# A change to a kernel

A Trainium2 kernel in raw Bass. Each change is traced through the code before it is run; then its result is given, and at the end why.

## The inputs

From the reference program:

~~~python
kernel_name = 'mk_flamingo_gated_d1_seqx_r2_5986d2'
~~~

The reference program's inputs, by name, type and shape:

~~~text
x: float32 [4, 1024, 512]
ctx_1024: float32 [4, 1024, 512]
mask_BxS2_bk0: bool [4, 1024]
g_xattn: float32 [1]
g_ffn: float32 [1]
L0_xattn_rms_scale: float32 [512]
L0_xattn_q_w: float32 [4, 512, 128]
L0_xattn_kv_w: float32 [2, 1, 512, 128]
L0_xattn_out_w: float32 [4, 128, 512]
L0_ffn_router_w: float32 [8, 512]
L0_ffn_lora_down: float32 [8, 16, 512]
L0_ffn_lora_up: float32 [8, 512, 16]
~~~

## The kernel

This version passes the check below. Parts that the changes do not touch are left out, as marked.

~~~python
from contextlib import ExitStack
import numpy as np
import concourse.bass as bass
from concourse import mybir
F32 = mybir.dt.float32
F32R = mybir.dt.float32r
U8 = mybir.dt.uint8
I32 = mybir.dt.int32
ALU = mybir.AluOpType
ACT = mybir.ActivationFunctionType
AX = mybir.AxisListType
P = 128
B, S, D = 4, 1024, 512
NH, HD = 4, 128
E, R, TOPK = 8, 16, 2
ER = E * R
KC = D // P
CH = 512
NC = S // CH
T = CH // P
GK = 256
# ... lines 22 to 25 left out
def rope_tables():
# ... lines 27 to 36 left out
    keys = np.stack([cos[:, :S], sin[:, :S]], 1)
    queries = np.stack([cos[:, S:] * scale, sin[:, S:] * scale], 1)
    return np.ascontiguousarray(queries), np.ascontiguousarray(keys)
def gated_block(nc, x, ctx_in, mask, g_xattn, g_ffn, rms_scale, q_w, kv_w, out_w, router_w,
                lora_down, lora_up, q_table, k_table, out):
    stack = ExitStack()
    with stack:
        def sb(name, shape, dt=F32):
            return stack.enter_context(nc.sbuf_tensor(name, shape, dt))
        def sem(name):
            return stack.enter_context(nc.semaphore(name))
        wq = [sb(f"wq_{p}", [P, KC, NH * HD], F32R) for p in "hl"]
        wkv = [sb(f"wkv_{p}", [P, 2, KC, HD], F32R) for p in "hl"]
# ... lines 50 to 53 left out
        qtab = sb("qtab", [P, 2, S])
# ... lines 55 to 64 left out
        xT = [sb(f"xT_{p}", [P, KC, CH], F32R) for p in "hl"]
        qT = [sb(f"qT_{p}", [P, NH, CH], F32R) for p in "hl"]
        kT = [sb(f"kT_{p}", [P, S], F32R) for p in "hl"]
        v = [sb(f"v_{p}", [P, S // P, HD], F32R) for p in "hl"]
        q_swap = sb("q_swap", [P, CH])
        q_sin = sb("q_sin", [P, CH])
        q_rot = sb("q_rot", [P, CH])
        probs = sb("probs", [P, 4 * S])
        pT = [sb(f"pT_{p}", [P, 4, CH], F32R) for p in "hl"]
# ... lines 74 to 95 left out
        bank = [stack.enter_context(nc.psum_tensor(f"bank{i}", [P, 512], F32)) for i in range(3)]
        lg = stack.enter_context(nc.psum_tensor("lg", [P, 1024], F32))
        tp = [stack.enter_context(nc.psum_tensor(f"tp{i}", [P, 512], F32)) for i in range(2)]
        enc = stack.enter_context(nc.psum_tensor("enc", [P, 512], F32))
        tbank, qbank = bank[0:2], bank[2]
        raw_q = probs[:, 0:2048].rearrange("p (h k n) -> p h k n", h=NH, k=KC)
        raw_o = norm[:, :, :]
        raw_kv = x2[:, 0:2, :].rearrange("p c (k n) -> p c k n", k=KC)
        raw_dn = x2[:, 2, :]
# ... lines 105 to 110 stand in the diff
            aux_full rms_ok rt_ok dn_w_full dn_w_hi dn_w_ok up_w_full up_w_hi up_w_ok wq_hi wq_ok wo_hi wo_ok
            wkv_hi wkv_ok flags_ok flag_step const_step
            x_in0 x_in1 ln1_bn ln1_stats ln1_scales xn_ready tx_full tx_hi tx_done ty_full ty_hi ty_done
            q_full q_swapped q_sin_ok q_cos_ok q_sum q_hi q_done
            lg_full lg_min ex_done rec_done nrm_done tp_full tp_hi tp_done pv_full pv_hi pv_done
            op_full res_done ln2_bn ln2_stats ln2_var ln2_scales y_ready aff_ready up_full fin_done stored
            rt_full rt_read rt_neg gate_step rt_exp gate_ok dn_full dn_hi dn_done
            ctx_in_s ktab_in mask_b_in bias_ok ctx_bn ctx_stats ctx_rms ctx_inv ctx_normed tc_full tc_hi tc_done
# ... lines 119 to 124 stand in the diff
        def load_flags(eng, b):
            long_path = eng.value_load(flags[0:1, bass.ds(2 * b, 1)], min_val=0, max_val=1)
# ... lines 127 to 133 left out
        class SHORT:
            nk = GK // P
            unit = 4
            blocks = 1
            bt = GK // P
            ahead = True
        class LONG:
            nk = S // P
            unit = 1
            blocks = 2
            bt = 4
            ahead = False
# ... lines 146 to 152 left out
        def _(sp):
# ... lines 154 to 161 left out
            def load_ctx(b, long_path, group):
                def body(path):
# ... lines 164 to 168 left out
                    for k in range(path.blocks):
# ... lines 170 to 173 left out
                        sp.dma_start(ctx_raw[:, 0:path.bt, :],
                                     ctx_in[bass.ds(b, 1), bass.ds(first, n), :]
                                     .rearrange("o (t p) d -> p (o t) d", p=P)).then_inc(s["ctx_in_s"], 16 * (2 // path.blocks))
# ... lines 177 to 201 left out
            def step(b, cc, first=False, last=False):
# ... lines 203 to 208 left out
                if cc == NC - 1 and not last:
                    lp_now, _ = load_flags(sp, b)
# ... lines 211 to 221 left out
        def _(pool):
# ... lines 223 to 240 left out
            def ln1(c):
                hold(pool, "ln1_stats", (c + 1) * T)
                pool.tensor_scalar(var1[:, :], mv1[:, :, 1], 1.0 + RMS_EPS, LN_EPS * RMS_EPS, ALU.mult, ALU.add)\
                    .then_inc(s["ln1_scales"], 1)
                pool.tensor_scalar(nm1[:, :], mv1[:, :, 0], -1.0, 0.0, ALU.mult, ALU.add).then_inc(s["ln1_scales"], 1)
                pool.wait_ge(s["ln1_scales"], c * 3 + 2)
                pool.tensor_tensor(rs1[:, :], var1[:, :], neg_half[:, :], ALU.pow).then_inc(s["ln1_scales"], 1)
            def xn(c, cc):
                hold(pool, "ln1_scales", c * 3 + 3)
                for t in range(T):
                    pool.tensor_scalar(norm[:, t, :], xb[cc][:, t, :], nm1[:, t:t + 1], rs1[:, t:t + 1],
                                       ALU.add, ALU.mult).then_inc(s["xn_ready"], 1)
            def ctx_norm(b, path, k):
                w = 2 // path.blocks
                t0 = k * path.bt
                at = b * 6 + k * 3
                m, var = mvc[:, t0:t0 + path.bt, 0], mvc[:, t0:t0 + path.bt, 1]
                square, total, inv = (smallc[:, t0:t0 + path.bt, i] for i in range(3))
                pool.wait_ge(s["ctx_stats"], b * 8 + (t0 + path.bt) * path.unit)
                pool.tensor_tensor(square, m, m, ALU.mult).then_inc(s["ctx_rms"], w)
                pool.wait_ge(s["ctx_rms"], at + w)
                pool.tensor_tensor(total, square, var, ALU.add).then_inc(s["ctx_rms"], w)
                hold(pool, "ctx_rms", at + 2 * w)
                pool.tensor_scalar(total, total, RMS_EPS, 1.0, ALU.add, ALU.mult).then_inc(s["ctx_rms"], w)
                pool.wait_ge(s["ctx_rms"], at + 3 * w)
                pool.tensor_tensor(inv, total, neg_half[:, 0:path.bt], ALU.pow).then_inc(s["ctx_inv"], w)
                hold(pool, "ctx_inv", b * 2 + (k + 1) * w)
                for j in range(path.bt):
                    pool.tensor_scalar(ctx_raw[:, j, :], ctx_raw[:, j, :], smallc[:, t0 + j, 2:3], 1.0,
                                       ALU.mult, ALU.mult).then_inc(s["ctx_normed"], path.unit)
            def k_sines(b, path, k):
                n = path.bt * P
                w = 2 // path.blocks
                pool.wait_ge(s["k_swapped"], b * 4 + (k + 1) * w * 2)
                pool.wait_ge(s["ktab_in"], 16 * (b * 2 + (k + 1) * w))
# ... lines 276 to 282 stand in the diff
                at = (c * T + t) * 3
                hold(pool, "ln2_stats", c * T + t + 1)
                pool.tensor_scalar(m[:, 0:1], mv2[:, t, 1:2], LN_EPS, 1.0, ALU.add, ALU.mult).then_inc(s["ln2_var"], 1)
                pool.wait_ge(s["ln2_var"], at + 1)
                pool.tensor_tensor(m[:, 1:2], m[:, 0:1], neg_half[:, 0:1], ALU.pow).then_inc(s["ln2_var"], 1)
                hold(pool, "ln2_var", at + 2)
                pool.tensor_scalar(m[:, 2:3], mv2[:, t, 0:1], -1.0, m[:, 1:2], ALU.mult, ALU.mult).then_inc(s["ln2_var"], 1)
                pool.tensor_scalar(m[:, 3:4], m[:, 1:2], t12[:, 1:2], 1.0, ALU.mult, ALU.add).then_inc(s["ln2_scales"], 1)
                hold(pool, "ln2_var", at + 3)
                pool.tensor_scalar(m[:, 4:5], m[:, 2:3], t12[:, 1:2], 1.0, ALU.mult, ALU.mult).then_inc(s["ln2_scales"], 1)
            def affine(c, t):
                hold(pool, "y_ready", c * T + t + 1)
                pool.tensor_scalar(x2[:, t, :], x2[:, t, :], small2[:, t, 3:4], small2[:, t, 4:5],
                                   ALU.mult, ALU.add).then_inc(s["aff_ready"], 1)
            def prologue():
# ... lines 298 to 304 left out
                lp, _ = load_flags(pool, 0)
# ... lines 306 to 310 left out
            def step(b, cc, first=False, last=False):
# ... lines 312 to 321 left out
                if cc == NC - 1 and not last:
                    lp, _ = load_flags(pool, b + 1)
# ... lines 324 to 326 left out
            def outputs(c, ncc, new_batch, path, last):
                if path:
                    ctx_norm(new_batch, path, 0)
# ... lines 330 to 345 stand in the diff
            pipeline(pool, step)
        @block.scalar
        def _(act):
            act.wait_ge(s["g_in"], 32)
            act.activation(t12[:, :], gates_in[:, :], ACT.Tanh).then_inc(s["tanh_ok"], 1)
            def hi(dst, src, wait, at, done, inc=1):
                act.wait_ge(s[wait], at)
                act.activation(dst, src, ACT.Copy).then_inc(s[done], inc)
            def tx_hi(n, tiles=range(T)):
                for t in tiles:
                    hi(xT[0][:, :, t * P:(t + 1) * P], tbank[t % 2][:, :].rearrange("p (k n) -> p k n", k=KC),
                       "tx_full", n * T + t + 1, "tx_hi")
            def ty_hi(c, tiles=range(T)):
                for t in tiles:
                    hi(xT[0][:, :, t * P:(t + 1) * P], tbank[t % 2][:, :].rearrange("p (k n) -> p k n", k=KC),
# ... lines 361 to 371 stand in the diff
                for qt in range(T):
                    i = h * T + qt
                    act.wait_ge(s["lg_min"], c * 16 + i + 1)
                    p = probs[:, o + qt * w:o + (qt + 1) * w]
                    act.activation(p, p, ACT.Exp, bias=lmin[:, i:i + 1], scale=-1.0,
                                   accum_out=lsum[:, i:i + 1]).then_inc(s["ex_done"], 1)
# ... lines 378 to 380 left out
            def pv_high(c, h):
                hi(eT[0][:, h, :], enc[:, :], "pv_full", c * NH + h + 1, "pv_hi")
            def y(c, t):
                act.wait_ge(s["ln2_scales"], (c * T + t) * 2 + 2)
                act.activation(norm[:, t, :], x2[:, t, :], ACT.Identity, bias=small2[:, t, 2:3],
                               scale=small2[:, t, 1:2]).then_inc(s["y_ready"], 1)
# ... lines 387 to 393 stand in the diff
                n = path.bt * P
# ... lines 395 to 408 stand in the diff
                for k in range(KC):
                    act.activation(wq[0][:, k, :].rearrange("p (h n) -> p h n", h=NH), raw_q[:, :, k, :], ACT.Copy,
# ... lines 411 to 416 left out
                for h in range(NH):
                    q_swap_halves(0, h)
                    q_high(0, h)
                act.wait_ge(s["flags_ok"], 1)
                lp, _ = load_flags(act, 0)
                def first_keys(path):
# ... lines 423 to 429 stand in the diff
                hi(wup[0][:, :], tbank[1][:, :], "up_w_full", 1, "up_w_hi")
                act.wait_ge(s["raw_w"], 32)
                for h in range(NH):
                    act.activation(wo[0][:, h, :], raw_o[:, h, :], ACT.Copy, scale=t12[:, 0:1]).then_inc(s["wo_hi"], 1)
# ... lines 434 to 436 left out
            def down_high(c):
                act.wait_ge(s["dn_full"], c + 1)
                act.activation(dT[0][:, :], tbank[1][:, :], ACT.Copy, scale=gate[:, 0:1]).then_inc(s["dn_hi"], 1)
            def attention(path, b, cc, first, last):
                c = b * NC + cc
                n = c + 1
                def exps_ahead(h):
                    if path.ahead:
                        exps(path, c, h)
                def weighted(h):
                    if not path.ahead:
                        for kt in range(path.nk):
                            tp_high(path, c, h, kt)
                    pv_high(c, h)
                    if not path.ahead and h < NH - 1:
                        exps(path, c, h + 1)
                def turned(h):
                    if path.ahead:
                        for kt in range(path.nk):
                            tp_high(path, c, h, kt)
# ... lines 457 to 459 left out
                exps_ahead(1)
                if not first:
                    ty_hi(c - 1, (2, 3))
                weighted(0)
# ... lines 464 to 519 stand in the diff
                def same_batch(path):
                    attention(path, b, cc, first, last)
# ... lines 522 to 524 left out
                if cc and not last:
                    lp2, _ = load_flags(act, b + 1)
# ... lines 527 to 532 left out
        def _(dve):
            dve.sem_inc(s["fin_done"], T)
            def lo(dst, src, high, wait, at, done, inc=1):
                dve.wait_ge(s[wait], at)
                dve.tensor_tensor(dst, src, high.bitcast(F32), ALU.subtract).then_inc(s[done], inc)
            def ln1(b, cc):
                c = b * NC + cc
                dve.wait_ge(s[f"x_in{cc}"], b * 16 + 16)
                for t in range(T):
                    dve.bn_stats(st6[:, 0, t, :], xb[cc][:, t, :]).then_inc(s["ln1_bn"], 1)
                for t in range(T):
                    hold(dve, "ln1_bn", c * T + t + 1)
                    dve.bn_aggr(mv1[:, t, :], st6[:, 0, t, :]).then_inc(s["ln1_stats"], 1)
# ... lines 546 to 549 left out
            def ty_lo(c, tiles=range(T)):
                for t in tiles:
                    lo(xT[1][:, :, t * P:(t + 1) * P], tbank[t % 2][:, :].rearrange("p (k n) -> p k n", k=KC),
                       xT[0][:, :, t * P:(t + 1) * P], "ty_hi", c * T + t + 1, "ty_done")
            def q_cos(n, ncc, h):
                i = n * NH + h
# ... lines 556 to 572 stand in the diff
                o = (h % 2) * 1024 if path.ahead else 0
                for qt in range(T):
                    i = h * T + qt
                    src = lg[:, qt * w:(qt + 1) * w] if path.ahead else lg[:, :]
                    hold(dve, "lg_full", c * 16 + (i | 1 if path.ahead else i) + 1)
                    dve.tensor_tensor_reduce(probs[:, o + qt * w:o + (qt + 1) * w], src, bias[:, 0:w], 1.0, 3.4e38,
                                             ALU.add, ALU.min, lmin[:, i:i + 1]).then_inc(s["lg_min"], 1)
            def normalize(path, c, h):
                w = path.nk * P
                o = (h % 2) * 1024 if path.ahead else 0
                dve.wait_ge(s["ex_done"], c * 16 + (h + 1) * T)
                dve.reciprocal(lrec[:, h * T:(h + 1) * T], lsum[:, h * T:(h + 1) * T]).then_inc(s["rec_done"], 1)
                dve.wait_ge(s["rec_done"], c * NH + h + 1)
                for qt in range(T):
                    p = probs[:, o + qt * w:o + (qt + 1) * w]
                    dve.tensor_scalar(p, p, lrec[:, h * T + qt:h * T + qt + 1], None, ALU.mult).then_inc(s["nrm_done"], 1)
# ... lines 589 to 594 left out
            def residual(c, cc, t, first):
                if not first:
                    dve.wait_ge(s["stored"], c * 16)
                dve.wait_ge(s["op_full"], c * T + t + 1)
                dve.tensor_tensor(x2[:, t, :], tp[t % 2][:, :], xb[cc][:, t, :], ALU.add)\
                    .then_inc(s["res_done"], 1)
            def ln2_stats(c, t):
                dve.wait_ge(s["res_done"], c * T + t + 1)
                dve.bn_stats(st6[:, 1, t, :], x2[:, t, :]).then_inc(s["ln2_bn"], 1)
                hold(dve, "ln2_bn", c * T + t + 1)
                dve.bn_aggr(mv2[:, t, :], st6[:, 1, t, :]).then_inc(s["ln2_stats"], 1)
            def ctx_stats(b, path, k):
                w = 2 // path.blocks
                dve.wait_ge(s["ctx_in_s"], 16 * (b * 2 + (k + 1) * w))
                for j in range(path.bt):
                    kt = k * path.bt + j
                    dve.bn_stats(st6[:, 2, j, :], ctx_raw[:, j, :]).then_inc(s["ctx_bn"], path.unit)
                    hold(dve, "ctx_bn", b * 8 + (kt + 1) * path.unit)
                    dve.bn_aggr(mvc[:, kt, :], st6[:, 2, j, :]).then_inc(s["ctx_stats"], path.unit)
            def mask_bias(b, path):
                m = path.nk * P
                dve.wait_ge(s["mask_b_in"], (b + 1) * 16)
                dve.tensor_scalar(bias[:, 0:m], mask_u8[:, 0:m], -FILL, FILL, ALU.mult, ALU.add)\
                    .then_inc(s["bias_ok"], 1)
# ... lines 619 to 638 stand in the diff
                dve.wait_ge(s["k_cos"], at)
                dve.wait_ge(s["k_sin"], at)
                dve.tensor_tensor(q_rot[:, 0:n], q_rot[:, 0:n], q_sin[:, 0:n], ALU.add).then_inc(s["k_sum"], w)
# ... lines 642 to 649 stand in the diff
                    n[0] += 1
                    ins.then_inc(s["gate_step"], 1)
# ... lines 652 to 655 left out
                dve.tensor_copy(l, tbank[0][:, 0:E]).then_inc(s["rt_read"], 1)
                hold(dve, "rt_read", b + 1)
                link(dve.max(rt[:, 1, :], l))
                dve.tensor_scalar(rt[:, 2, 0:1], rt[:, 1, 0:1], -1.0, None, ALU.mult).then_inc(s["rt_neg"], 1)
# ... lines 660 to 674 left out
                dve.scalar_tensor_tensor(out=gate[:, 0:1], in0=rt[:, 7, 1:2], scalar=rt[:, 7, 2:3],
                                         in1=t12[:, 1:2], op0=ALU.mult, op1=ALU.mult).then_inc(s["gate_ok"], 1)
            def down_low(gates, c):
                dve.wait_ge(s["gate_ok"], gates)
                dve.wait_ge(s["dn_hi"], c + 1)
                dve.scalar_tensor_tensor(out=dT[1][:, :], in0=tbank[1][:, :], scalar=gate[:, 0:1], in1=dT[0][:, :].bitcast(F32),
                                         op0=ALU.mult, op1=ALU.subtract).then_inc(s["dn_done"], 1)
            def final(c, t):
                dve.wait_ge(s["up_full"], c * T + t + 1)
                dve.wait_ge(s["aff_ready"], c * T + t + 1)
                dve.tensor_tensor(x2[:, t, :], tbank[t % 2][:, :], x2[:, t, :], ALU.add)\
                    .then_inc(s["fin_done"], 1)
            def split_scaled(raw, dst, high, scale, wait, at, done):
                dve.wait_ge(s[wait], at)
                dve.scalar_tensor_tensor(out=dst, in0=raw, scalar=scale, in1=high.bitcast(F32),
                                         op0=ALU.mult, op1=ALU.subtract).then_inc(s[done], 1)
# ... lines 691 to 707 left out
            def prologue():
# ... lines 709 to 712 left out
                dve.tensor_scalar(rms1[:, :], tbank[1][:, 0:KC], 1.0, None, ALU.add).then_inc(s["rms_ok"], 1)
# ... lines 714 to 726 left out
                for h in range(NH):
                    q_cos(0, 0, h)
                    q_sum(0, h)
                    q_low(0, h)
                lp, _ = load_flags(dve, 0)
                def first_keys(path):
                    for k in range(path.blocks):
# ... lines 734 to 743 stand in the diff
                for h in range(NH):
                    split_scaled(raw_o[:, h, :], wo[1][:, h, :], wo[0][:, h, :], t12[:, 0:1], "wo_hi", h + 1, "wo_ok")
            def attention(path, b, cc, first, last):
                c = b * NC + cc
# ... lines 748 to 760 stand in the diff
                            tp_low(path, c, h, kt)
# ... lines 762 to 783 stand in the diff
                    tx_lo(n)
                weighted(1)
# ... lines 786 to 839 stand in the diff
                def same_batch(path):
                    attention(path, b, cc, first, last)
# ... lines 842 to 844 left out
                if cc and not last:
                    lp2, _ = load_flags(dve, b + 1)
# ... lines 847 to 854 left out
        def _(pe):
            def product(dst, a, b, steps):
                last = None
                for i in range(steps):
                    for j, (p, q) in enumerate(((0, 0), (0, 1), (1, 0))):
                        last = pe.matmul(dst, a(p, i), b(q, i), start=(i == 0 and j == 0),
                                         stop=(i == steps - 1 and j == 2), skip_group_check=True)
                return last
# ... lines 863 to 868 left out
            def tx(n, waits):
                for t in range(T):
                    if t < 2:
                        waits(t)
                    else:
                        pe.wait_ge(s["tx_done"], n * T + t - 1)
# ... lines 875 to 884 left out
            def router(b, c):
                pe.wait_ge(s["ty_done"], c * T + 3)
                product(tbank[0][:, 0:E], lambda p, k: xT[p][:, k, 0:1].to_broadcast([P, P]),
                        lambda q, k: wrt[q][:, k, :], KC).then_inc(s["rt_full"], 1)
            def down(c):
# ... lines 890 to 909 stand in the diff
                for qt in range(T):
                    i = c * 16 + h * T + qt
                    if h or qt:
                        if path.ahead and h and qt % 2 == 0:
                            pe.wait_ge(s["lg_min"], i - T + 2)
                        elif not path.ahead:
                            pe.wait_ge(s["lg_min"], i)
                    for half in range(max(1, w // 512)):
                        n = min(w, 512)
                        dst = lg[:, qt * w:(qt + 1) * w] if path.ahead else lg[:, half * n:(half + 1) * n]
                        last = product(dst, lambda p, _: qT[p][:, h, qt * P:(qt + 1) * P],
                                       lambda q, _: kT[q][:, half * n:(half + 1) * n], 1)
                    last.then_inc(s["lg_full"], 1)
            def turn_probs(path, c, h, kt, first):
                w = path.nk * P
                o = (h % 2) * 1024 if path.ahead else 0
                at = (c * NH + h) * 8
                if path.ahead and h:
                    pe.wait_ge(s["tp_done"], at - 4 + 4 * kt)
                elif not path.ahead and kt >= 2:
                    pe.wait_ge(s["tp_done"], at + kt - 1)
                elif not path.ahead and h:
                    pe.wait_ge(s["tp_done"], at)
# ... lines 933 to 937 left out
                last.then_inc(s["tp_full"], path.unit)
            def weigh_values(path, c, h, kt):
                slot = (h % 2) * 2 + kt if path.ahead else kt % 4
                pe.wait_ge(s["tp_done"], (c * NH + h) * 8 + (kt + 1) * path.unit)
# ... lines 942 to 949 left out
            def attention(path, b, cc, first, last):
                c = b * NC + cc
                n = c + 1
                def others(h):
# ... lines 954 to 957 left out
                    if h == 1:
                        def waits(t):
                            if t == 0 and cc:
                                pe.wait_ge(s["rt_read"], b + 1)
                            elif t == 1 and not first:
                                pe.wait_ge(s["dn_done"], c)
                        if not first:
                            down(c - 1)
# ... lines 966 to 975 stand in the diff
                    if path.ahead:
                        if h < NH - 1:
                            logits(path, c, h + 1)
# ... lines 979 to 992 left out
            def out_proj(c, t):
                if t < 2:
                    pe.wait_ge(s["wo_ok"], NH)
                    pe.wait_ge(s["tp_done"], (c + 1) * NH * 8)
                    pe.wait_ge(s["pv_done"], (c + 1) * NH)
                else:
                    pe.wait_ge(s["res_done"], c * T + t - 1)
                product(tp[t % 2][:, :], lambda p, h: eT[p][:, h, t * P:(t + 1) * P],
                        lambda q, h: wo[q][:, h, :], NH).then_inc(s["op_full"], 1)
            def turn_ctx(b, path, k):
                for j in range(path.bt):
                    kt = k * path.bt + j
                    pe.wait_ge(s["ctx_normed"], b * 8 + (kt + 1) * path.unit)
                    if kt >= 2:
                        pe.wait_ge(s["tc_done"], b * 8 + (kt - 1) * path.unit)
                    for kk in range(KC):
                        last = turn(tbank[kt % 2][:, kk * P:(kk + 1) * P], ctx_raw[:, j, kk * P:(kk + 1) * P])
                    last.then_inc(s["tc_full"], path.unit)
            def k_proj(b, path, k, rotations):
                w = 2 // path.blocks
                n = path.bt * P
                pe.wait_ge(s["tc_done"], b * 8 + (k + 1) * path.bt * path.unit)
                if k:
# ... lines 1016 to 1029 stand in the diff
                pe.wait_ge(s["k_done"], (b + 1) * 2)
                pe.wait_ge(s["v_done"], (b + 1) * 2)
                pe.wait_ge(s["bias_ok"], b + 1)
            def outputs(c, new_batch, path, last):
                n = c + 1
                keys = path.blocks if new_batch is not None else 0
# ... lines 1036 to 1062 stand in the diff
                def same_batch(path):
                    attention(path, b, cc, first, last)
# ... lines 1065 to 1067 left out
                if cc and not last:
                    lp2, _ = load_flags(pe, b + 1)
# ... lines 1070 to 1074 left out
            pe.transpose(tbank[1][:, 0:KC], raw_rms, ident[0:KC, 0:KC]).then_inc(s["aux_full"], 1)
# ... lines 1076 to 1079 left out
            for h in range(NH):
                q_proj(0, h)
            pe.wait_ge(s["wkv_ok"], KC)
            pe.wait_ge(s["flags_ok"], 1)
            lp, _ = load_flags(pe, 0)
# ... lines 1085 to 1094 stand in the diff
            for k in range(KC):
                last = turn(tbank[0][:, k * P:(k + 1) * P], raw_dn[:, k * P:(k + 1) * P])
# ... lines 1097 to 1129 left out
~~~

## The check

Each version is built for the chip and then run in the instruction-level simulator with its race detector on. The run must end, and the outputs must be finite and agree with the reference within bounds. A version can fail by a data race, a semaphore race, a deadlock, NaN or inf, wrong values, a read of memory that it has not written, or a refusal by the build. The simulator fills memory that was never written with NaN and refuses most reads of bytes that still belong to an earlier tile.

## Change 1, to the kernel above

~~~diff
--- before.py
+++ after.py
@@ -105,6 +105,10 @@
         raw_up = x2[:, 3, :].rearrange("p (k n) -> p k n", k=KC)
         raw_router = q_swap[0:E, :]
         raw_rms = q_sin[0:KC, 0:P]
+        ctxT = [p.rearrange("p s n -> p (s n)") for p in (pT[0][:, :, :], pT[1][:, :, :])]
+        def ctx_part(p, path):
+            n = path.bt * P
+            return ctxT[p][:, 0:KC * n].rearrange("p (k n) -> p k n", k=KC)
         ctx_raw = probs[:, 2048:4096].rearrange("p (t d) -> p t d", t=4)
         mask_row = bias[0:1, :].bitcast(U8)
         names = """passed g_in raw_w raw_kv_in raw_dn_in raw_up_in raw_aux_in tab_in mask_in ident_ok const_ok tanh_ok
@@ -119,6 +123,11 @@
             k_full k_swapped k_sin k_cos k_sum k_hi k_done v_full v_hi v_done"""
         s = {n: sem("s_" + n) for n in names.split()}
         block = stack.enter_context(nc.Block())
+        def rotation(h):
+            proj = (qbank[:, :], qbank[:, :], lg[:, 0:512], lg[:, 512:1024])[h]
+            if h == 2:
+                return proj, probs[:, 0:512], probs[:, 1024:1536], probs[:, 1536:2048]
+            return proj, q_swap[:, :], q_sin[:, :], q_rot[:, :]
         def hold(eng, name, value):
             eng.wait_ge(s[name], value)
             eng.sem_inc(s["passed"], 1)
@@ -276,7 +285,8 @@
                 pool.tensor_tensor(q_sin[:, 0:n], q_swap[:, 0:n], ktab[:, 1, 0:n], ALU.mult).then_inc(s["k_sin"], w)
             def q_sine(c, cc, h):
                 pool.wait_ge(s["q_swapped"], (c * NH + h + 1) * 2)
-                pool.tensor_tensor(q_sin[:, :], q_swap[:, :], qtab[:, 1, cc * CH:(cc + 1) * CH], ALU.mult)\
+                _, swapped, sines, _ = rotation(h)
+                pool.tensor_tensor(sines, swapped, qtab[:, 1, cc * CH:(cc + 1) * CH], ALU.mult)\
                     .then_inc(s["q_sin_ok"], 1)
             def ln2(c, t):
                 m = small2[:, t, :]
@@ -330,16 +340,15 @@
                 if not last:
                     q_sine(c + 1, ncc, 2)
                 ln2(c, 0)
-                if not last:
-                    q_sine(c + 1, ncc, 3)
-                ln2(c, 1)
                 if path:
                     k_sines(new_batch, path, 0)
-                ln2(c, 2)
+                if not last:
+                    q_sine(c + 1, ncc, 3)
                 if path and path.blocks == 2:
                     ctx_norm(new_batch, path, 1)
                     k_sines(new_batch, path, 1)
-                ln2(c, 3)
+                for t in range(1, T):
+                    ln2(c, t)
                 for t in range(T):
                     affine(c, t)
             prologue()
@@ -361,11 +370,12 @@
                        "ty_full", c * T + t + 1, "ty_hi")
             def q_swap_halves(n, h):
                 act.wait_ge(s["q_full"], n * NH + h + 1)
-                act.activation(q_swap[0:64, :], qbank[64:128, :], ACT.Copy).then_inc(s["q_swapped"], 1)
-                act.activation(q_swap[64:128, :], qbank[0:64, :], ACT.Copy).then_inc(s["q_swapped"], 1)
+                proj, swapped, _, _ = rotation(h)
+                act.activation(swapped[0:64, :], proj[64:128, :], ACT.Copy).then_inc(s["q_swapped"], 1)
+                act.activation(swapped[64:128, :], proj[0:64, :], ACT.Copy).then_inc(s["q_swapped"], 1)
             def q_high(n, h):
                 act.wait_ge(s["q_sum"], n * NH + h + 1)
-                act.activation(qT[0][:, h, :], q_rot[:, :], ACT.Copy).then_inc(s["q_hi"], 1)
+                act.activation(qT[0][:, h, :], rotation(h)[3], ACT.Copy).then_inc(s["q_hi"], 1)
             def exps(path, c, h):
                 w = path.nk * P
                 o = (h % 2) * 1024 if path.ahead else 0
@@ -387,7 +397,7 @@
             def ctx_high(b, path, k):
                 for j in range(path.bt):
                     kt = k * path.bt + j
-                    hi(xT[0][:, :, j * P:(j + 1) * P], tbank[kt % 2][:, :].rearrange("p (k n) -> p k n", k=KC),
+                    hi(ctx_part(0, path)[:, :, j * P:(j + 1) * P], tbank[kt % 2][:, :].rearrange("p (k n) -> p k n", k=KC),
                        "tc_full", b * 8 + (kt + 1) * path.unit, "tc_hi", path.unit)
             def k_swap_halves(b, path, k):
                 w = 2 // path.blocks
@@ -395,14 +405,17 @@
                 act.wait_ge(s["k_full"], b * 2 + (k + 1) * w)
                 act.activation(q_swap[0:64, 0:n], qbank[64:128, 0:n], ACT.Copy).then_inc(s["k_swapped"], w)
                 act.activation(q_swap[64:128, 0:n], qbank[0:64, 0:n], ACT.Copy).then_inc(s["k_swapped"], w)
-            def kv_high(b, path, k):
+            def k_high(b, path, k):
                 w = 2 // path.blocks
                 n = path.bt * P
                 at = b * 2 + (k + 1) * w
                 act.wait_ge(s["k_sum"], at)
                 act.activation(kT[0][:, k * n:(k + 1) * n], q_rot[:, 0:n], ACT.Copy).then_inc(s["k_hi"], w)
+            def v_high(b, path, k):
+                w = 2 // path.blocks
+                n = path.bt * P
                 hi(v[0][:, k * path.bt:(k + 1) * path.bt, :], enc[:, 0:n].rearrange("p (t n) -> p t n", n=HD),
-                   "v_full", at, "v_hi", w)
+                   "v_full", b * 2 + (k + 1) * w, "v_hi", w)
             def prologue():
                 act.wait_ge(s["rms_ok"], 1)
                 act.wait_ge(s["raw_w"], 16)
@@ -423,7 +436,8 @@
                     for k in range(path.blocks):
                         ctx_high(0, path, k)
                         k_swap_halves(0, path, k)
-                        kv_high(0, path, k)
+                        k_high(0, path, k)
+                        v_high(0, path, k)
                     exps(path, 0, 0)
                 either(act, lp, first_keys)
                 hi(wdn[0][:, :, :], tbank[0][:, :].rearrange("p (k n) -> p k n", k=KC), "dn_w_full", 1, "dn_w_hi")
@@ -464,56 +478,49 @@
                 if cc and not first:
                     router_exp(b)
                 turned(1)
+                exps_ahead(2)
                 if not first:
                     act.wait_ge(s["gate_ok"], b + cc)
                     down_high(c - 1)
                 if not last:
-                    tx_hi(n, (0, 1))
-                exps_ahead(2)
-                if not last:
-                    tx_hi(n, (2, 3))
+                    tx_hi(n)
                 weighted(1)
                 turned(2)
                 exps_ahead(3)
-                if not last:
-                    q_swap_halves(n, 0)
-                    if not path.ahead:
-                        q_high(n, 0)
-                weighted(2)
-                if not last and path.ahead:
-                    q_high(n, 0)
-                turned(3)
-                if not last:
-                    q_swap_halves(n, 1)
-                    if not path.ahead:
-                        q_high(n, 1)
-                weighted(3)
-                if not last and path.ahead:
-                    q_high(n, 1)
+                for h in (0, 1):
+                    if h:
+                        turned(3)
+                    if not last:
+                        q_swap_halves(n, h)
+                        q_high(n, h)
+                    weighted(2 + h)
             def outputs(c, new_batch, path, last):
+                keys = path.blocks if new_batch is not None else 0
                 if not last:
                     q_swap_halves(c + 1, 2)
                     q_high(c + 1, 2)
-                y(c, 0)
-                if not last:
-                    q_swap_halves(c + 1, 3)
-                    q_high(c + 1, 3)
-                keys = path.blocks if new_batch is not None else 0
                 if keys:
                     ctx_high(new_batch, path, 0)
-                y(c, 1)
+                    k_swap_halves(new_batch, path, 0)
+                y(c, 0)
                 if keys:
-                    k_swap_halves(new_batch, path, 0)
-                y(c, 2)
+                    k_high(new_batch, path, 0)
+                if not last:
+                    q_swap_halves(c + 1, 3)
                 if keys:
-                    kv_high(new_batch, path, 0)
+                    v_high(new_batch, path, 0)
+                if not last:
+                    q_high(c + 1, 3)
                 if keys == 2:
                     ctx_high(new_batch, path, 1)
                     k_swap_halves(new_batch, path, 1)
-                    kv_high(new_batch, path, 1)
+                    k_high(new_batch, path, 1)
+                    v_high(new_batch, path, 1)
+                y(c, 1)
+                if not last:
+                    exps(path, c + 1, 0)
+                y(c, 2)
                 y(c, 3)
-                if not last:
-                    exps(path, c + 1, 0)
             def step(b, cc, first=False, last=False):
                 c = b * NC + cc
                 lp, _ = load_flags(act, b)
@@ -556,17 +563,19 @@
                 if not (isinstance(i, int) and i == 0):
                     dve.wait_ge(s["q_done"], i)
                 dve.wait_ge(s["q_swapped"], (i + 1) * 2)
-                dve.tensor_tensor(q_rot[:, :], qbank[:, :], qtab[:, 0, ncc * CH:(ncc + 1) * CH], ALU.mult)\
+                proj, _, _, rotated = rotation(h)
+                dve.tensor_tensor(rotated, proj, qtab[:, 0, ncc * CH:(ncc + 1) * CH], ALU.mult)\
                     .then_inc(s["q_cos_ok"], 1)
             def q_sum(n, h):
                 i = n * NH + h
                 dve.wait_ge(s["q_cos_ok"], i + 1)
                 dve.wait_ge(s["q_sin_ok"], i + 1)
-                dve.tensor_tensor(q_rot[:, :], q_rot[:, :], q_sin[:, :], ALU.add).then_inc(s["q_sum"], 1)
+                _, _, sines, rotated = rotation(h)
+                dve.tensor_tensor(rotated, rotated, sines, ALU.add).then_inc(s["q_sum"], 1)
             def q_low(n, h):
                 i = n * NH + h
                 dve.wait_ge(s["q_hi"], i + 1)
-                dve.tensor_tensor(qT[1][:, h, :], q_rot[:, :], qT[0][:, h, :].bitcast(F32), ALU.subtract)\
+                dve.tensor_tensor(qT[1][:, h, :], rotation(h)[3], qT[0][:, h, :].bitcast(F32), ALU.subtract)\
                     .then_inc(s["q_done"], 1)
             def minima(path, c, h):
                 w = path.nk * P
@@ -619,20 +628,19 @@
             def ctx_low(b, path, k):
                 for j in range(path.bt):
                     kt = k * path.bt + j
-                    lo(xT[1][:, :, j * P:(j + 1) * P], tbank[kt % 2][:, :].rearrange("p (k n) -> p k n", k=KC),
-                       xT[0][:, :, j * P:(j + 1) * P], "tc_hi", b * 8 + (kt + 1) * path.unit, "tc_done", path.unit)
+                    lo(ctx_part(1, path)[:, :, j * P:(j + 1) * P], tbank[kt % 2][:, :].rearrange("p (k n) -> p k n", k=KC),
+                       ctx_part(0, path)[:, :, j * P:(j + 1) * P], "tc_hi", b * 8 + (kt + 1) * path.unit, "tc_done", path.unit)
             def k_cos(b, path, k, rotations):
                 w = 2 // path.blocks
                 n = path.bt * P
                 at = b * 2 + (k + 1) * w
                 if k:
                     dve.wait_ge(s["k_done"], at - w)
-                else:
-                    dve.wait_ge(s["q_done"], rotations)
+                dve.wait_ge(s["q_done"], rotations)
                 dve.wait_ge(s["k_swapped"], at * 2)
                 dve.wait_ge(s["ktab_in"], 16 * at)
                 dve.tensor_tensor(q_rot[:, 0:n], qbank[:, 0:n], ktab[:, 0, 0:n], ALU.mult).then_inc(s["k_cos"], w)
-            def kv_low(b, path, k):
+            def k_low(b, path, k):
                 w = 2 // path.blocks
                 n = path.bt * P
                 at = b * 2 + (k + 1) * w
@@ -642,8 +650,11 @@
                 dve.wait_ge(s["k_hi"], at)
                 dve.tensor_tensor(kT[1][:, k * n:(k + 1) * n], q_rot[:, 0:n],
                                   kT[0][:, k * n:(k + 1) * n].bitcast(F32), ALU.subtract).then_inc(s["k_done"], w)
+            def v_low(b, path, k):
+                w = 2 // path.blocks
+                n = path.bt * P
                 lo(v[1][:, k * path.bt:(k + 1) * path.bt, :], enc[:, 0:n].rearrange("p (t n) -> p t n", n=HD),
-                   v[0][:, k * path.bt:(k + 1) * path.bt, :], "v_hi", at, "v_done", w)
+                   v[0][:, k * path.bt:(k + 1) * path.bt, :], "v_hi", b * 2 + (k + 1) * w, "v_done", w)
             def router(b):
                 n = [0]
                 def link(ins):
@@ -734,10 +745,12 @@
                         ctx_stats(0, path, k)
                         ctx_low(0, path, k)
                         k_cos(0, path, k, NH)
-                        kv_low(0, path, k)
+                        k_low(0, path, k)
+                        v_low(0, path, k)
                     dve.wait_ge(s["const_ok"], 1)
                     mask_bias(0, path)
                     minima(path, 0, 0)
+                    normalize(path, 0, 0)
                 either(dve, lp, first_keys)
                 lo(wdn[1][:, :, :], tbank[0][:, :].rearrange("p (k n) -> p k n", k=KC), wdn[0][:, :, :], "dn_w_hi", 1, "dn_w_ok")
                 lo(wup[1][:, :], tbank[1][:, :], wup[0][:, :], "up_w_hi", 1, "up_w_ok")
@@ -748,13 +761,15 @@
                 n = c + 1
                 ncc = 1 - cc
                 def turned(h):
-                    normalize(path, c, h)
                     if path.ahead:
                         for kt in range(path.nk):
                             tp_low(path, c, h, kt)
                 def minima_ahead(h):
                     if path.ahead:
                         minima(path, c, h)
+                def normalize_ahead(h):
+                    if path.ahead:
+                        normalize(path, c, h)
                 def weighted(h):
                     if not path.ahead:
                         for kt in range(path.nk):
@@ -762,22 +777,22 @@
                     pv_low(c, h)
                     if not path.ahead and h < NH - 1:
                         minima(path, c, h + 1)
-                def q_rotated(h):
-                    q_sum(n, h)
-                    q_low(n, h)
+                        normalize(path, c, h + 1)
                 turned(0)
                 if not first:
                     ty_lo(c - 1, (0, 1))
                 minima_ahead(1)
+                if not last:
+                    ln1(b + cc, ncc)
                 if not first:
                     ty_lo(c - 1, (2, 3))
-                if not last:
-                    ln1(b + cc, ncc)
+                normalize_ahead(1)
                 weighted(0)
                 if cc:
                     router(b)
                 turned(1)
                 minima_ahead(2)
+                normalize_ahead(2)
                 if not first:
                     down_low(b + cc, c - 1)
                 if not last:
@@ -786,54 +801,65 @@
                 turned(2)
                 minima_ahead(3)
                 if not first:
-                    for t in range(T):
-                        final(c - 1, t)
-                for h in (0, 1):
-                    if h:
-                        turned(3)
-                    if not last:
-                        q_cos(n, ncc, h)
-                        if not path.ahead:
-                            q_rotated(h)
-                    weighted(2 + h)
-                    if not last and path.ahead:
-                        q_rotated(h)
+                    final(c - 1, 0)
+                    final(c - 1, 1)
+                normalize_ahead(3)
+                if not last:
+                    q_cos(n, ncc, 0)
+                if not first:
+                    final(c - 1, 2)
+                    final(c - 1, 3)
+                if not last:
+                    q_sum(n, 0)
+                    q_low(n, 0)
+                weighted(2)
+                turned(3)
+                if not last:
+                    q_cos(n, ncc, 1)
+                    q_sum(n, 1)
+                    q_low(n, 1)
+                weighted(3)
             def outputs(c, cc, new_batch, path, first, last):
                 n = c + 1
                 keys = path.blocks if new_batch is not None else 0
+                def residual_stats(t):
+                    residual(c, cc, t, first)
+                    ln2_stats(c, t)
                 if keys:
                     ctx_stats(new_batch, path, 0)
                     mask_bias(new_batch, path)
                 if not last:
                     q_cos(n, 1 - cc, 2)
                     q_sum(n, 2)
-                residual(c, cc, 0, first)
-                ln2_stats(c, 0)
+                residual_stats(0)
                 if not last:
                     q_low(n, 2)
+                if keys:
+                    ctx_low(new_batch, path, 0)
+                    k_cos(new_batch, path, 0, n * NH + 3)
+                    k_low(new_batch, path, 0)
+                if not last:
+                    if keys:
+                        dve.wait_ge(s["k_done"], new_batch * 2 + 2 // keys)
                     q_cos(n, 1 - cc, 3)
                     q_sum(n, 3)
                 if keys:
-                    ctx_low(new_batch, path, 0)
-                residual(c, cc, 1, first)
-                ln2_stats(c, 1)
+                    v_low(new_batch, path, 0)
                 if not last:
                     q_low(n, 3)
-                if keys:
-                    k_cos(new_batch, path, 0, (n + 1) * NH)
-                residual(c, cc, 2, first)
-                ln2_stats(c, 2)
-                if keys:
-                    kv_low(new_batch, path, 0)
                 if keys == 2:
                     ctx_stats(new_batch, path, 1)
                     ctx_low(new_batch, path, 1)
-                    k_cos(new_batch, path, 1, None)
-                    kv_low(new_batch, path, 1)
-                residual(c, cc, 3, first)
-                ln2_stats(c, 3)
+                    k_cos(new_batch, path, 1, (n + 1) * NH)
+                    k_low(new_batch, path, 1)
+                    v_low(new_batch, path, 1)
+                residual_stats(1)
                 if not last:
                     minima(path, n, 0)
+                residual_stats(2)
+                if not last:
+                    normalize(path, n, 0)
+                residual_stats(3)
             def step(b, cc, first=False, last=False):
                 c = b * NC + cc
                 lp, _ = load_flags(dve, b)
@@ -890,20 +916,29 @@
                 pe.wait_ge(s["ty_done"], (c + 1) * T)
                 product(tbank[1][:, :], lambda p, k: wdn[p][:, k, :], lambda q, k: xT[q][:, k, :], KC)\
                     .then_inc(s["dn_full"], 1)
-            def up(c):
-                pe.wait_ge(s["dn_done"], c + 1)
-                for t in range(T):
-                    if t >= 2:
+            def up(c, tiles=range(T)):
+                for t in tiles:
+                    if t < 2:
+                        pe.wait_ge(s["dn_done"], c + 1)
+                    else:
                         pe.wait_ge(s["fin_done"], T + c * T + t - 1)
                     product(tbank[t % 2][:, :], lambda p, _: dT[p][:, t * P:(t + 1) * P],
                             lambda q, _: wup[q][:, :], 1).then_inc(s["up_full"], 1)
             def q_proj(n, h):
                 pe.wait_ge(s["tx_done"], (n + 1) * T)
-                if not (isinstance(n, int) and n == 0 and h == 0):
+                start = isinstance(n, int) and n == 0
+                if h < 2 and not (start and h == 0):
                     pe.wait_ge(s["q_swapped"], (n * NH + h) * 2)
                     pe.wait_ge(s["q_cos_ok"], n * NH + h)
-                product(qbank[:, :], lambda p, k: wq[p][:, k, h * HD:(h + 1) * HD],
+                elif h >= 2 and not start:
+                    pe.wait_ge(s["lg_min"], n * 16)
+                product(rotation(h)[0], lambda p, k: wq[p][:, k, h * HD:(h + 1) * HD],
                         lambda q, k: xT[q][:, k, :], KC).then_inc(s["q_full"], 1)
+            def first_logits(path, n):
+                pe.wait_ge(s["q_swapped"], (n + 1) * NH * 2)
+                pe.wait_ge(s["q_cos_ok"], (n + 1) * NH)
+                pe.wait_ge(s["q_done"], n * NH + 3)
+                logits(path, n, 0)
             def logits(path, c, h):
                 w = path.nk * P
                 pe.wait_ge(s["q_done"], c * NH + h + 1)
@@ -966,10 +1001,12 @@
                         if not last:
                             tx(n, waits)
                     if h == 2:
+                        if not first:
+                            up(c - 1, (0, 1))
                         if not last:
                             q_proj(n, 0)
                         if not first:
-                            up(c - 1)
+                            up(c - 1, (2, 3))
                     if h == 3 and not last:
                         q_proj(n, 1)
                 for h in range(NH):
@@ -1016,14 +1053,14 @@
                     pe.wait_ge(s["k_cos"], b * 2 + k)
                 else:
                     pe.wait_ge(s["q_cos_ok"], rotations)
-                product(qbank[:, 0:n], lambda p, kk: wkv[p][:, 0, kk, :], lambda q, kk: xT[q][:, kk, 0:n], KC)\
+                product(qbank[:, 0:n], lambda p, kk: wkv[p][:, 0, kk, :], lambda q, kk: ctx_part(q, path)[:, kk, :], KC)\
                     .then_inc(s["k_full"], w)
             def v_proj(b, path, k):
                 w = 2 // path.blocks
                 if k:
                     pe.wait_ge(s["v_done"], b * 2 + k)
                 for j in range(path.bt):
-                    last = product(enc[:, j * P:(j + 1) * P], lambda p, kk: xT[p][:, kk, j * P:(j + 1) * P],
+                    last = product(enc[:, j * P:(j + 1) * P], lambda p, kk: ctx_part(p, path)[:, kk, j * P:(j + 1) * P],
                                    lambda q, kk: wkv[q][:, 1, kk, :], KC)
                 last.then_inc(s["v_full"], w)
             def keys_there(b):
@@ -1036,27 +1073,25 @@
                 if not last:
                     q_proj(n, 2)
                 out_proj(c, 0)
-                if not last:
-                    q_proj(n, 3)
                 if keys:
                     pe.wait_ge(s["fin_done"], n * T)
                     turn_ctx(new_batch, path, 0)
-                out_proj(c, 1)
-                if keys:
-                    k_proj(new_batch, path, 0, (n + 1) * NH)
-                out_proj(c, 2)
+                    k_proj(new_batch, path, 0, n * NH + 2)
+                if not last:
+                    q_proj(n, 3)
                 if keys:
                     v_proj(new_batch, path, 0)
                 if keys == 2:
                     turn_ctx(new_batch, path, 1)
                     k_proj(new_batch, path, 1, None)
                     v_proj(new_batch, path, 1)
+                out_proj(c, 1)
+                if keys:
+                    keys_there(new_batch)
+                if not last:
+                    first_logits(path, n)
+                out_proj(c, 2)
                 out_proj(c, 3)
-                if not last:
-                    if keys:
-                        keys_there(new_batch)
-                    pe.wait_ge(s["lg_min"], (c + 1) * 16)
-                    logits(path, n, 0)
             def step(b, cc, first=False, last=False):
                 c = b * NC + cc
                 lp, _ = load_flags(pe, b)
@@ -1085,10 +1120,10 @@
             def first_keys(path):
                 for k in range(path.blocks):
                     turn_ctx(0, path, k)
-                    k_proj(0, path, k, NH)
+                    k_proj(0, path, k, 2)
                     v_proj(0, path, k)
                 keys_there(0)
-                logits(path, 0, 0)
+                first_logits(path, 0)
             either(pe, lp, first_keys)
             pe.wait_ge(s["raw_dn_in"], 16)
             pe.wait_ge(s["raw_up_in"], 16 * KC)
~~~

### Trace

1. Hunks in order.
- Names: `ctxT`/`ctx_part` view `pT` as context storage.
- `rotation(h)`: heads 0 and 1 keep `qbank`; head 2 uses `lg[:, 0:512]` with three pieces of `probs[:, 0:2048]`; head 3 uses `lg[:, 512:1024]` with `q_swap`, `q_sin`, `q_rot`.
- Pool: `q_sine` uses `rotation`; `k_sines(0)` comes before `q_sine(3)`; `ln2(1..3)` come last.
- Scalar: swap and high use `rotation`; `ctx_high` writes `pT[0]`; `kv_high` is split; attention and outputs are reordered.
- Vector: the same splits; `normalize` runs a head earlier; `ln1` precedes `ty_lo(c - 1, (2, 3))`; `final` is split in pairs; `k_cos` always waits on `q_done`; an extra `k_done` wait is added.
- PE: `up` is split; `q_proj` has new waits; `first_logits` is new; the projections read `ctx_part`; outputs are reordered.

2. Shapes. `pT` holds 4*512 = 2048 elements per partition. LONG needs KC*n = 4*512 = 2048 and SHORT 4*256 = 1024, so both fit. `pT` is F32R, as `xT` was, so the matmul operands and the `bitcast(F32)` are unchanged in kind. `lg` is 4 KiB per partition after three 2 KiB tensors, so its halves are whole banks. No allocation grows.

3. Do context writes to `pT` race with the value products? Scalar's `ctx_high` waits `tc_full`, which PE raises after `out_proj(c, 0)`, itself after `tp_done` and `pv_done` are full. The Trainium skill on TensorE states that matmuls complete in program order, so earlier reads are finished. Vector's reads of `pT[0]` are covered by `tp_done`. For LONG block 1, `turn_ctx(1)` follows `v_proj(0)` on PE, and `k_proj(0)` already waited all of block 0's `tc_done`. The next attention's `tp_high` waits a still later `tp_full`. These orders close.

4. Does head 2's use of `probs[:, 0:2048]` hit live probabilities? Scalar reaches `q_swap_halves(c + 1, 2)` after `tp_high` of head 3 waited `tp_full`, for SHORT and LONG alike, so PE's reads are over. Pool writes 1024:1536 after `q_swapped`; Vector writes 1536:2048 after the same semaphore. `ctx_raw` starts at 2048 and does not overlap. `minima(n, 0)` overwrites the area later: `q_sum(2)` waited `q_sin_ok`, and `q_low(2)` waited `q_hi`, so Pool's and Scalar's reads are finished. In the prologue the area held `raw_q`; the wait for those weights before `q_proj` is left out, but `q_full` for head 2 follows the products that read all of `wq`.

5. `lg` as projection bank. `q_proj(n, 2)` waits `lg_min` at n*16; each chunk makes 4 heads * 4 tiles = 16 increments, so the last minima of chunk n-1 are over. Head 3 writes the other bank while Scalar and Vector read head 2's, so no collision arises. `first_logits` waits `q_swapped` (n+1)*8 and `q_cos_ok` (n+1)*4, so both projections have been read before PE rewrites `lg`. For n = 0 no earlier logits have used it in the printed lines.

6. `qbank` against the keys. `k_proj` waits `q_cos_ok` n*4+2: head 1's cosine product is done, and that product had waited both swaps. Prologue: 2, the same meaning. Block 1 waits `k_cos`, whose instruction waited `k_swapped`. The next `q_proj(n, 0)` comes after `keys_there` on PE, whose `k_done` covers the last readers. This closes.

7. `q_swap`, `q_sin`, `q_rot` order with keys: head 1, key block 0, head 3, key block 1. Scalar writes the key swap after `q_high(1)`, which waited `q_sum`, hence Pool's sine. It writes head 3's swap after `k_high`, which waited `k_sum`, hence `k_sin`. Pool overwrites `q_sin` only after those swaps. Vector's `q_cos(3)` waits `k_done` at `new_batch * 2 + 2 // keys`: +2 for SHORT, whose increment is 2, and +1 for LONG. `k_cos(1)` waits `q_done` (n+1)*4, and `q_low(3)` precedes it. This closes.

8. Deadlock in outputs, LONG keys. PE: q2, out0, ctx0, k0, q3, v0, ctx1, k1, v1, out1, logits, out2, out3. Scalar: swap 2, high 2, ctx0, k swap, y0, k high, swap 3, v high, high 3, block 1, y1, exps, y2, y3. Vector: stats, q2, residual 0, low 2, ctx low, k0, q3, v low, low 3, block 1, residual 1, minima, residual 2, normalize, residual 3. Pool: norm 0, sine 2, ln2(0), k sine, sine 3, norm 1, k sine, ln2(1..3), affine.
`y(0)` needs `ln2(0)`, which needs only residual 0. `q_low(3)` follows `v_high`, and `v_full` needs nothing later. `out_proj(2)` needs residual 1, which needs only out1. `exps` follows `minima`, before `normalize`. No cycle. Without keys the same lists shorten.

9. Deadlock in attention. SHORT, head 2: PE's `up(0, 1)` precedes `q_proj(n, 0)`; Vector does final 0 and 1, then `normalize(3)`, whose exps precede the swap on Scalar; then `q_cos(0)`, then final 2 and 3. `up(2)` waits T+(c-1)T+1 = c*T+1, met by final 0. `normalize_ahead(2)` precedes `down_low`, and Scalar's exps 2 precede `down_high`. LONG gets `normalize(h + 1)` inside `weighted`, after Scalar's matching exps become reachable. PE's placement of `others` within a head is left out. Head 0 is normalized once: in the prologue or in the previous outputs, for both paths.

10. `ln1` moved ahead of `ty_lo(c - 1, (2, 3))`. Pool's `xn` writes `norm`, which PE's `ty` reads. Formerly `ln1_stats` came after Vector had waited `ty_hi` for all four tiles; now it comes after two only. Does Pool wait separately before `xn`? The body of `xn` holds only `ln1_scales`; its call site, in Pool's `step` (lines 312 to 321), is left out. A wait on the `ty` transposes there would close it; its absence would leave `norm[:, 2:4, :]` open to a race. The printed lines decide neither, so this stays a risk, not a finding.

11. Other reuse. New keys overwrite `kT` after `k_full`, later on PE than old logits; `enc` is written after `pv_done`; `qT` is rewritten after `q_full`, likewise later. Next-chunk `lmin` writes follow `ex_done` waits. `ctx_raw` reloads rest on unprinted SP waits that did not change.

12. Forecast: the reassigned buffers and banks carry matching waits, and the engine orders admit no cycle. The riskiest new access is head 2's use of `lg` and `probs`, closed by `pe.wait_ge(s["lg_min"], n * 16)` and the `tp_full` waits. The leftover doubt is a race on `norm` if Pool's unseen step has no wait. A pass is the likelier result.

Verdict before the run: it passes the check (chance of passing: 71 in 100).

### Result

The version failed with a data race.

~~~text
PsumBankConflict: PSUM bank conflict (core 0): PE WRITE(bank0) and the earlier DVE READ(bank0) both use PSUM bank 0, partitions 0-31, and nothing orders them: the earlier instruction is DVE instruction #237 and engine PE is only synchronized with DVE instructions through #236.
Prior Instruction I-3889 : DVE TensorTensor wait:S[s_tx_hi]>=R[DVE_tmp_3886] out=[dt.float32r@xT_l_set+256:[[2048, 128], [512, 4], [1, 128]]] in=[dt.float32@bank0_set:[[512, 128], [1, 512]], dt.float32@xT_h_set+256:[[2048, 128], [512, 4], [1, 128]]] op=AluOpType.subtract  update:S[s_tx_done]++1
Current Instruction I-7655 :  PE Matmult wait:S[s_dn_done]>=R[PE_tmp_7373] out=[dt.float32@bank0_set:[[512, 128], [1, 512]]] in=[dt.float32r@wup_h_set:[[512, 128], [1, 512]], dt.float32r@dT_h_set:[[512, 128], [1, 128]]] start_tensor_calc=True stop_tensor_calc=False tile_size=(128, 128) tile_position=(0, 0) 
~~~

## Trying a fix

The earlier access, I-3889, is Vector's `tx_lo` for tile 2: it writes `xT_l_set+256`, which is 2 * `P`, and reads bank 0, `tbank[2 % 2]`. The later one, PE's I-7655, has `wup_h` and `dT_h` as inputs and waits `s_dn_done`: it is tile 0 of `up`, writing bank 0. Vector runs `down_low` before `tx_lo(n)`, so `dn_done` says nothing of those reads. Formerly `q_proj(n, 0)`, which waits `tx_done` at `(n + 1) * T`, stood before `up(c - 1)`; the change put `up(c - 1, (0, 1))` ahead of it. Tile 1 has the same gap with tile 3 in bank 1. The repair can supply that count before both tiles, where a next chunk exists. Waiting at the call keeps the new order and spares any unprinted `up` call with no such transposes.

~~~diff
--- before.py
+++ after.py
@@ -1003,4 +1003,6 @@
                     if h == 2:
                         if not first:
+                            if not last:
+                                pe.wait_ge(s["tx_done"], (n + 1) * T)
                             up(c - 1, (0, 1))
                         if not last:
~~~

The count covers all four `tx_lo` reads, each after its `tx_hi`, so banks 0 and 1 are free on both readers. No cycle arises: Vector and Scalar reach these splits before `final` or `turned(2)`, and `q_proj(n, 0)` next needs the same count. The last chunk has no such transposes, and `dn_done` follows the router's read. A later fault in the key handover or in the unprinted Pool step could still have been hidden. Chance of passing: 83 in 100.

The patched version passed the check.

The pass confirms that the `tx_done` wait orders the bank reads before `up`, and that no second fault stops this check. It cures the race; the patched version was not run on a chip. `(n + 1) * T` is one more than tile 0 needs, since tile 2's split is counted at `n * T + 3`, so PE gives up a possible overlap of tile 0 with tile 3's split. The new order stays. No other printed place needs it.

## Why change 1 failed

In `tx`, tiles 2 and 3 wait `n * T + t - 1`, so PE ends it knowing only that tiles 0 and 1 have been split. Before the change the full count inside `q_proj` protected the banks.

The rule is on the Trainium skill's PSUM page: a PE write and a Vector read at once in one bank and quadrant collide, which raises an error and mostly gives the reader wrong data. A chip is exposed; whether this overlap happens on one was not run.

The trace in hindsight. Step 9 cited "PE's `up(0, 1)` precedes `q_proj(n, 0)`" and tested it only for deadlock. No step asked which wait `up` lost by moving ahead of `q_proj`. Step 12's "the reassigned buffers and banks carry matching waits" left these two banks out, since they were not reassigned but only used in a new order.

Left-out lines inside PE's attention could have held another wait; the message shows none that helped.

Step 4's "the products that read all of `wq`" is too strong: head 2's product reads only its own columns, for all four k. The order against `raw_q` rests on the weight waits left out.

Step 8's "`out_proj(2)` needs residual 1" is off by one tile: its wait is `res_done` at c*T+1, which residual 0 meets, and it is `out_proj(3)` that needs residual 1. Neither order makes a cycle.

Step 10's doubt about `norm` was not the fault. The patched version keeps that `ln1` order, and no race was reported for it.

To carry over. When a change moves a write ahead of another call on the same engine, list the waits inside the call it used to follow. Then check, for a PE write like this one, that the waits that still stand before the write, its own or earlier ones on PE, cover every last access by another engine to the PSUM banks it writes.
